# A change to a kernel

A Trainium2 kernel in Tile. Each change is traced through the code before it is run; then its result is given, and at the end why.

## The inputs

The reference program's inputs, by name, type and shape:

~~~text
L0_attn_a_x: float32 [4, 512, 256]
L0_attn_a_qkv_w: float32 [16, 48]
L0_attn_a_conv_w0: float32 [8, 1, 3, 3]
L0_attn_a_conv_b0: float32 [8]
L0_attn_a_conv_w1: float32 [8, 1, 3, 3]
L0_attn_a_conv_b1: float32 [8]
L0_attn_a_proj_w: float32 [16, 16]
L0_attn_a_proj_b: float32 [16]
L0_attn_a_ln_w: float32 [16]
L0_attn_a_ln_b: float32 [16]
L0_attn_b_w_qkv: float32 [768, 256]
L0_attn_b_b_qkv: float32 [768]
L0_ffn_gate_W_packed: int32 [2048, 128]
L0_ffn_gate_scales: float32 [2048, 8]
L0_ffn_up_W_packed: int32 [2048, 128]
L0_ffn_up_scales: float32 [2048, 8]
L0_ffn_down_W_packed: int32 [256, 1024]
L0_ffn_down_scales: float32 [256, 64]
~~~

## The kernel

This version passes the check below. Parts that the changes do not touch are left out, as marked.

~~~python
from contextlib import ExitStack
import numpy as np
import concourse.bass as bass
import concourse.tile as tile
from concourse import mybir
from concourse.masks import make_identity
from concourse._compat import with_exitstack
F32 = mybir.dt.float32
F16 = mybir.dt.float16
I32 = mybir.dt.int32
AF = mybir.ActivationFunctionType
ALU = mybir.AluOpType
AX = mybir.AxisListType
P = 128
B, H, W = 4, 512, 256
C = 16
HEADS, HD = 16, 16
MLP = 2048
NH = MLP // P
EPS = 1e-5
MASK = -1e30
def bcast(ap, axis, n):
    shape = list(ap.shape)
    shape.insert(axis, n)
    return ap.unsqueeze(axis).broadcast_to(shape)
# ... lines 26 to 51 left out
):
    nc = tc.nc
    PE_ONLY = {mybir.EngineType.PE}
    const = ctx.enter_context(tc.tile_pool(name="const", bufs=1, side="left"))
    wpool = ctx.enter_context(tc.tile_pool(name="wffn", bufs=1, side="left"))
    dram = ctx.enter_context(tc.tile_pool(name="dram", bufs=2, space=bass.MemoryType.DRAM))
    side = ctx.enter_context(tc.tile_pool(name="ps2", bufs=2, space=bass.MemoryType.PSUM))
    single = ctx.enter_context(tc.tile_pool(name="ps1", bufs=1, space=bass.MemoryType.PSUM))
    fbank = ctx.enter_context(tc.tile_pool(name="ps3", bufs=3, space=bass.MemoryType.PSUM))
    def pair(name):
        return side.tile([P, 2, 512], F32, tag="pair", name=name)
    def one(name):
        return single.tile([P, 512], F32, tag="one", name=name)
    ident = const.tile([P, P], F32, name="ident")
    make_identity(nc, ident)
    mhalf = const.tile([P, 8], F32, name="mhalf")
    nc.vector.memset(mhalf, -0.5)
    X = [const.tile([P, 4, W], F32, name=f"X{b}") for b in range(B)]
    Wf = {
        name: [[wpool.tile([P, 512], F32, name=f"{name}{par}_{q}") for q in range(4)] for par in range(2)]
        for name in ("g", "u", "d")
    }
    def inv_root(dst, var, scale=1.0):
        n = dst.shape[-1]
        nc.gpsimd.tensor_scalar(dst, var, scale, EPS, ALU.mult, ALU.add)
        nc.gpsimd.tensor_tensor(dst, dst, mhalf[:, 0:n], ALU.pow)
    def newton_root(y, var, t, scale):
        nc.vector.tensor_scalar(var, var, scale, EPS, ALU.mult, ALU.add)
        nc.vector.tensor_scalar(t.bitcast(I32), var.bitcast(I32), 1, None, ALU.logical_shift_right)
        nc.vector.tensor_scalar(y.bitcast(I32), t.bitcast(I32), -1.0, float(0x5F3759DF), ALU.mult, ALU.add)
        for _ in range(3):
            nc.vector.tensor_tensor(t, y, y, ALU.mult)
            nc.vector.scalar_tensor_tensor(t, t, -0.5, var, ALU.mult, ALU.mult)
            nc.vector.scalar_tensor_tensor(y, t, 1.5, y, ALU.add, ALU.mult)
    def window_consts(aw):
        c = {}
        wrep = aw.tile([P, 48], F32, name="wrep")
        nc.scalar.dma_start(out=wrep, in_=qkv_w.unsqueeze(0).broadcast_to([8, C, 48]))
        prep = aw.tile([P, C], F32, name="prep")
        nc.scalar.dma_start(out=prep, in_=proj_w.unsqueeze(0).broadcast_to([8, C, C]))
        sh = aw.tile([P, 3, 8], F32, name="sh")
        nc.scalar.dma_start(out=sh, in_=shift)
        cw = aw.tile([P, 2, 3, 3, 8], F32, name="cw")
        for k, src in enumerate((conv_w0, conv_w1)):
            nc.scalar.dma_start(
                out=cw[:, k].rearrange("p a b c -> p (a b c)"), in_=src.broadcast_to([P, 72])
            )
        lnw = aw.tile([P, C], F32, name="lnw")
        nc.gpsimd.dma_start(out=lnw, in_=ln_w.broadcast_to([P, C]))
        lnb = aw.tile([P, 4], F32, name="lnb")
        for c4 in range(4):
            nc.gpsimd.dma_start(
                out=lnb[32 * c4 : 32 * c4 + 32, :],
                in_=ln_b.rearrange("o (i c) -> o i c", c=4)[:, :, c4].broadcast_to([32, 4]),
            )
        cbcol = aw.tile([C, 1], F32, name="cbcol")
        for k in range(2):
            nc.gpsimd.dma_start(
                out=cbcol[8 * k : 8 * k + 8, :], in_=conv_b[:, 64 * k : 64 * k + 8].rearrange("o c -> c o")
            )
        pbrow = aw.tile([1, C], F32, name="pbrow")
        nc.gpsimd.dma_start(out=pbrow, in_=proj_b)
        ones = aw.tile([C, P], F32, name="ones")
        nc.vector.memset(ones, 1.0)
        halves = aw.tile([P, 64, 2], F32, name="halves")
        iv = ident.rearrange("p (n t) -> p n t", t=2)
        nc.vector.tensor_tensor(halves[:, :, 0], iv[:, :, 0], iv[:, :, 1], ALU.add)
        nc.vector.tensor_scalar(halves[:, :, 0], halves[:, :, 0], 0.5, None, ALU.mult)
        nc.vector.tensor_copy(halves[:, :, 1], halves[:, :, 0])
        c.update(lnb=lnb, halves=halves.rearrange("p n t -> p (n t)"))
        yield c
        bw = aw.tile([P, 7, 8, 8], F32, name="bw")
        groups = wrep.rearrange("p (g d) -> p g d", d=8)
        for g0, g1, dst in ((0, 4, bw[:, 0:4].rearrange("p g d j -> p g j d")), (4, 6, bw[:, 4:6])):
            nc.vector.tensor_tensor(
                dst, bcast(bcast(sh[:, 1, :], 1, g1 - g0), 3, 8), bcast(groups[:, g0:g1], 2, 8), ALU.mult
            )
        wc = aw.tile([P, 2, 3, 8], F32, name="wc")
        nc.vector.tensor_tensor(wc[:, 0], cw[:, 0, 1, :, :], bcast(wrep[:, 32:40], 1, 3), ALU.mult)
        nc.vector.tensor_tensor(wc[:, 1], cw[:, 1, :, 1, :], bcast(wrep[:, 40:48], 1, 3), ALU.mult)
        def spread(dst, mask, w8):
            nc.vector.tensor_tensor(dst, bcast(mask, 2, 8), bcast(w8, 1, 8), ALU.mult)
        spread(bw[:, 6], sh[:, 1, :], wc[:, 0, 1, :])
        for t in (0, 2):
            near = aw.tile([P, 8, 8], F32, name=f"near{t}")
            spread(near, sh[:, t, :], wc[:, 0, t, :])
            nc.vector.tensor_tensor(bw[:, 6], bw[:, 6], near, ALU.add)
        taps = aw.tile([P, 3, 8, 8], F32, name="taps")
        for t in range(3):
            spread(taps[:, t], sh[:, 1, :], wc[:, 1, 2 - t, :])
        c.update(bw=bw.rearrange("p g j d -> p (g j d)"), taps=taps.rearrange("p t j d -> p (t j d)"))
        yield c
        pm = aw.tile([P, 1], F32, name="pm")
        nc.vector.tensor_reduce(pm, prep, AX.X, ALU.add)
        nc.vector.tensor_scalar(pm, pm, 1.0 / C, None, ALU.mult)
        nc.vector.tensor_scalar(prep, prep, pm, None, ALU.subtract)
        pw = aw.tile([P, 8, C], F32, name="pw")
        nc.vector.tensor_tensor(
            pw.rearrange("p j (c i) -> p j c i", c=4),
            bcast(bcast(sh[:, 1, :], 2, 4), 3, 4),
            bcast(prep.rearrange("p (i c) -> p c i", c=4), 1, 8),
            ALU.mult,
        )
        bm = aw.tile([1, 1], F32, name="bm")
        nc.vector.tensor_reduce(bm, pbrow, AX.X, ALU.add)
        nc.vector.tensor_scalar(bm, bm, 1.0 / C, None, ALU.mult)
        nc.vector.tensor_scalar(pbrow, pbrow, bm, None, ALU.subtract)
        cbm = aw.tile([C, P], F32, name="cbm")
        nc.vector.tensor_scalar(cbm, ones, cbcol, None, ALU.mult)
        ps = one("pbp")
        nc.tensor.matmul(ps[:, 0:C], cbm, prep[0:C, :], start=True, stop=False)
        nc.tensor.matmul(ps[:, 0:C], ones[0:1, :], pbrow, start=False, stop=True)
        pb = aw.tile([P, C], F32, name="pb")
        nc.vector.tensor_copy(pb.rearrange("p (c i) -> p c i", c=4), ps[:, 0:C].rearrange("p (i c) -> p c i", c=4))
        lnp = aw.tile([P, C], F32, name="lnp")
        nc.vector.tensor_copy(lnp.rearrange("p (c i) -> p c i", c=4), lnw.rearrange("p (i c) -> p c i", c=4))
        c.update(lnw=lnp, pb=pb, pw=pw.rearrange("p j c -> p (j c)"))
        yield c
    def window_load(a2, b, eng=None, after=None):
        xa = a2.tile([P, 8, P], F32, tag="xa", name=f"xa{b}")
        for s in range(8):
            ins = (nc.sync if s % 2 == 0 else eng or nc.sync).dma_start(
                out=xa[:, s, :],
                in_=x[b].rearrange("(i s r) (h w) -> s i (r h) w", s=8, r=4, h=2)[s],
            )
            if after:
                queue_behind(ins, after)
        return xa
    def rows_load(b):
        nc.sync.dma_start(out=X[b], in_=x[b].rearrange("(i p) w -> p i w", p=P))
    def window_front(a1, a2, c, b, y, state):
        mv = a1.tile([P, 8, 2], F32, tag="mv", name=f"mva{b}")
        for s in range(8):
            st = a2.tile([P, 6], F32, tag="st", name=f"sta{b}_{s}")
            nc.vector.bn_stats(st, y[:, s, :])
            nc.vector.bn_aggr(mv[:, s, :], st)
        yield 3.5
        ps = one(f"pm{b}")
        mm = ps[:, 0:16].rearrange("p (s t) -> p s t", t=2)
        nc.tensor.matmul(ps[:, 0:16], c["halves"], mv.rearrange("p s t -> p (s t)"), start=True, stop=True)
        mean = a1.tile([P, 8], F32, tag="mean", name=f"mean{b}")
        nc.vector.tensor_scalar(mean, mm[:, :, 0], -1.0, None, ALU.mult)
        off = a1.tile([P, 8], F32, tag="off", name=f"off{b}")
        nc.vector.tensor_tensor(off, mv[:, :, 0], mean, ALU.add)
        nc.vector.tensor_tensor(off, off, off, ALU.mult)
        nc.vector.tensor_tensor(off, off, mm[:, :, 1], ALU.add)
        rs = a1.tile([P, 8], F32, tag="rs", name=f"rsa{b}")
        inv_root(rs, off)
        nc.vector.tensor_tensor(mean, mean, rs, ALU.mult)
        for s in range(8):
            nc.scalar.activation(
                y[:, s, :], y[:, s, :], AF.Identity, bias=mean[:, s : s + 1], scale=rs[:, s : s + 1]
            )
        yield 5.5
        yield 3.0
        if b > 1:
            yield 3.0
        ps = pair(f"yTp{b}")
        for s in range(8):
            nc.tensor.transpose(ps[:, s // 4, (s % 4) * P : (s % 4 + 1) * P], y[:, s, :], ident)
        yT = a1.tile([P, 8, P], F32, tag="yT", name=f"yT{b}")
        nc.scalar.copy(yT.rearrange("p s q -> p (s q)"), ps.rearrange("p a q -> p (a q)"))
        yield 1.5
        T = a2.tile([P, 8, 8, 8, 8], F32, tag="T", name=f"T{b}")
        lp = one(f"lepe{b}")
        for u in range(4):
            ps = pair(f"qkv{b}_{u}")
            for a in range(2):
                s = 2 * u + a
                nc.tensor.matmul(ps[:, a, 0:448], yT[:, s, :], c["bw"], start=True, stop=True)
                t0, t1 = (1 if s == 0 else 0), (2 if s == 7 else 3)
                nc.tensor.matmul(
                    lp[:, (s - 1 + t0) * 64 : (s - 1 + t1) * 64],
                    yT[:, s, :],
                    c["taps"][:, t0 * 64 : t1 * 64],
                    start=s == 0,
                    stop=s == 7,
                    skip_group_check=True,
                )
            nc.scalar.copy(
                T[:, 0:7, 2 * u : 2 * u + 2].rearrange("p g a j d -> p g a (j d)"),
                ps[:, :, 0:448].rearrange("p a (g e) -> p g a e", g=7),
            )
            yield 0.5
        nc.scalar.copy(T[:, 7].rearrange("p s j d -> p (s j d)"), lp)
        state[b] = (y, T)
    def window_parts(a1, a2, c, b, state):
        y, T = state[b]
        att = a1.tile([P, 8, 8, C], F32, tag="att", name=f"att{b}")
        state[b] = (y, att)
        tmp, got, es = {}, {}, {}
        def half(hf):
            return slice(4 * hf, 4 * hf + 4)
        def flat(t):
            return t.rearrange("p a b c -> p (a b c)")
        def bank(kind, br):
            if (kind, br) not in got:
                got[kind, br] = fbank.tile([P, 512], F32, tag="ps", name=f"{kind}{b}_{br}")
            return got[kind, br]
        def pile(dst, parts):
            for n, part in enumerate(parts):
                nc.tensor.matmul(dst, ident, part, start=n == 0, stop=n == len(parts) - 1)
        def fold(part, dst, last):
            for n in (4, 2):
                nc.vector.tensor_tensor(part(0, n), part(0, n), part(n, 2 * n), ALU.add)
            if last is None:
                nc.vector.tensor_tensor(dst, part(0, 1), part(1, 2), ALU.add)
            else:
                nc.vector.tensor_tensor(part(0, 1), part(0, 1), part(1, 2), ALU.add)
                nc.vector.tensor_tensor(dst, part(0, 1), last, ALU.add)
        def products(br, hf):
            t = a1.tile([P, 4, 8, 64], F32, tag="tmp", bufs=2, name=f"tq{b}_{br}_{hf}")
            if br == 0:
                ins = nc.vector.tensor_tensor(
                    t.rearrange("p s d (k q) -> p (s d) k q", k=8),
                    bcast(T[:, 0, half(hf)].rearrange("p s d q -> p (s d) q"), 2, 8),
                    bcast(T[:, 2, half(hf)].rearrange("p s d k -> p (s d) k"), 3, 8),
                    ALU.mult,
                )
                tmp["s", br, hf] = lambda d0, d1: t[:, :, d0:d1]
            else:
                ins = nc.vector.tensor_tensor(
                    t,
                    bcast(flat(T[:, 1]), 1, 4),
                    bcast(T[:, 3, half(hf)].rearrange("p k d j -> p k (d j)"), 2, 8),
                    ALU.mult,
                )
                tmp["s", br, hf] = lambda d0, d1: t.rearrange("p k s e -> p (k s) e")[:, :, 8 * d0 : 8 * d1]
            return ins
        def scores_here(br, hf):
            if hf == 0:
                got["sc", br] = a1.tile([P, 8, 64], F32, tag="sc", name=f"sc{b}_{br}")
            dst = got["sc", br][:, half(hf)]
            if br == 0:
                dst = dst.unsqueeze(2)
            else:
                dst = dst.rearrange("p k (s j) -> p (k s) j", j=8)
            fold(tmp["s", br, hf], dst, None)
        def scores_piled(br, hf):
            part = tmp["s", br, hf]
            dst = bank("sc", br)[:, 256 * hf : 256 * hf + 256]
            pile(dst, [part(d, d + 1) if br else part(d, d + 1)[:, :, 0] for d in range(8)])
            if hf:
                got["sc", br] = got["sc", br].rearrange("p (a n) -> p a n", a=8)
                got["piled", br] = True
        def peak(br):
            sc = got["sc", br]
            mx = a1.tile([P, 64], F32, tag="mx", name=f"mx{b}_{br}")
            sx = sc
            if ("piled", br) in got:
                sx = a1.tile([P, 8, 64], F32, tag="sc", name=f"sx{b}_{br}")
            if br == 0:
                sv, sxv = (t.rearrange("p s (k j) -> p s k j", k=8) for t in (sc, sx))
                mv = mx.rearrange("p (s j) -> p s j", j=8)
                nc.vector.tensor_reduce(mv, sv.rearrange("p s k j -> p s j k"), AX.X, ALU.max)
                nc.vector.tensor_tensor(sxv, sv, bcast(mv, 2, 8), ALU.subtract)
            else:
                nc.vector.tensor_reduce(mx, sc.rearrange("p k n -> p n k"), AX.X, ALU.max)
                nc.vector.tensor_tensor(sx, sc, bcast(mx, 1, 8), ALU.subtract)
            e = es[br] = a2.tile([P, 8, 8, 8], F32, tag="ek", name=f"ek{b}_{br}")
            nc.scalar.activation(flat(e), sx.rearrange("p a n -> p (a n)"), AF.Exp, scale=8.0 ** -0.5)
        def total_here(br):
            sm = got["sm", br] = a1.tile([P, 64], F32, tag="sm", name=f"sm{b}_{br}")
            order = "p s k j -> p s j k" if br == 0 else "p k s j -> p s j k"
            nc.vector.tensor_reduce(sm.rearrange("p (s j) -> p s j", j=8), es[br].rearrange(order), AX.X, ALU.add)
        def total_piled(br):
            got["sm", br] = one(f"sm{b}_{br}")[:, 0:64]
            pile(got["sm", br], [es[br][:, :, k] if br == 0 else es[br][:, k] for k in range(8)])
        def shares(br):
            e = es[br]
            inv = a1.tile([P, 8, 8], F32, tag="inv", name=f"inv{b}_{br}")
            nc.vector.reciprocal(inv.rearrange("p s j -> p (s j)"), got["sm", br])
            nc.vector.tensor_tensor(e, e, bcast(inv, 2, 8) if br == 0 else bcast(inv, 1, 8), ALU.mult)
        def weighted(br, hf):
            e = es[br]
            t = a1.tile([P, 4, 8, 64] if br == 0 else [P, 8, 4, 64], F32, tag="tmp", bufs=2, name=f"tv{b}_{br}_{hf}")
            if br == 0:
# ... lines 329 to 334 left out
                tmp["v", br, hf] = lambda k0, k1: t[:, :, k0:k1]
            else:
                nc.vector.tensor_tensor(
                    t.rearrange("p k s (j d) -> p k (s j) d", d=8),
# ... lines 339 to 344 left out
        def values_here(br, hf):
            dst = att[:, half(hf), :, 8 * br : 8 * br + 8]
            part = tmp["v", br, hf]
            for n in (4, 2, 1):
                nc.vector.tensor_tensor(part(0, n), part(0, n), part(n, 2 * n), ALU.add)
            nc.vector.tensor_tensor(
                dst, part(0, 1)[:, :, 0].rearrange("p s (j d) -> p s j d", d=8), T[:, 6 + br, half(hf)], ALU.add
            )
        def values_piled(br, hf):
            part = tmp["v", br, hf]
            dst = bank("va", br)[:, 256 * hf : 256 * hf + 256]
            pile(dst, [part(k, k + 1)[:, :, 0] for k in range(8)])
        def take_piled(br, hfs):
            rows = slice(4 * hfs[0], 4 * hfs[-1] + 4)
            nc.vector.tensor_tensor(
                att[:, rows, :, 8 * br : 8 * br + 8],
                bank("va", br)[:, 64 * rows.start : 64 * rows.stop].rearrange("p (s j d) -> p s j d", j=8, d=8),
                T[:, 6 + br, rows],
                ALU.add,
            )
# ... lines 365 to 368 left out
        )
    def window_middle(a1, a2, c, b, state):
        w = window_parts(a1, a2, c, b, state)
        for br in range(2):
            for hf in range(2):
                ins = w["products"](br, hf)
                if br == 0:
                    queue_behind(ins, state[b - 1, "moved"] if hf == 0 else state[f"f{b - 1}"])
                w["scores_here"](br, hf)
                yield 4.6
            w["peak"](br)
            yield 1.4
        for br in range(2):
            w["total_here"](br)
            w["shares"](br)
            yield 2.3
            for hf in range(2):
                w["weighted"](br, hf)
                w["values_here"](br, hf)
                yield 5.1
    def window_back(a1, a2, c, b, state):
        y, att = state[b]
        attf = att.rearrange("p s j c -> p s (j c)")
        zx = a1.tile([P, 4, W], F32, tag="yT", name=f"zx{b}")
        ss = a1.tile([P, 2, 32], F32, tag="ss", name=f"ss{b}")
        prs = {}
        def project(hf):
            n = f"{b}_{hf}"
            pss = pair(f"aTp{n}")
            ps = pss[:, 0, :]
            for s in range(4):
                nc.tensor.transpose(ps[:, s * P : (s + 1) * P], attf[:, 4 * hf + s], ident)
            aT = a1.tile([P, 4, P], F32, tag="aT", name=f"aT{n}")
            nc.scalar.copy(aT.rearrange("p s q -> p (s q)"), ps)
            yield 1.2
            ps = pss[:, 1, :]
            for s in range(4):
                nc.tensor.matmul(ps[:, s * P : (s + 1) * P], aT[:, s, :], c["pw"], start=True, stop=True)
            yield 0.0
            pr = prs[hf] = a2.tile([P, 32, C], F32, tag="pr", name=f"pr{n}")
            nc.vector.tensor_tensor(pr, ps.rearrange("p (n c) -> p n c", c=C), bcast(c["pb"], 1, 32), ALU.add)
            sq = a2.tile([P, 32, C], F32, tag="sq", name=f"sqa{n}")
            nc.scalar.activation(sq, pr, AF.Square)
            nc.vector.tensor_tensor(pr, pr, bcast(c["lnw"], 1, 32), ALU.mult)
            nc.vector.tensor_reduce(ss[:, hf], sq, AX.X, ALU.add)
            yield 1.8
        def turn():
            root = a1.tile([P, 2, 64], F32, tag="root", name=f"root{b}")
            newton_root(root[:, 0], ss.rearrange("p a n -> p (a n)"), root[:, 1], 1.0 / C)
            zs = []
            for hf in range(2):
                pr = prs[hf]
                nc.vector.tensor_tensor(pr, pr, bcast(root[:, 0, 32 * hf : 32 * hf + 32], 2, C), ALU.mult)
                z = a2.tile([P, 8, C, 4], F32, tag="sq", name=f"z{b}_{hf}")
                nc.vector.tensor_tensor(
                    z.rearrange("p j (c i) s -> p s j c i", c=4),
                    pr.rearrange("p (s j) (c i) -> p s j c i", s=4, c=4),
                    y[:, 4 * hf : 4 * hf + 4].rearrange("p s (j i c) -> p s j c i", j=8, c=4),
                    ALU.add,
                )
                zs.append(z)
            state[b, "z"] = zs
            yield 5.0
        def move():
            zd = dram.tile([4, 16, 16, 128], F32, tag="zd", name=f"zd{b}")
            pss = [pair(f"zT{b}_{k}") for k in range(2)]
            zss = [a1.tile([64, 8, 2, 64], F32, tag=("zs", "att")[k], name=f"zs{k}_{b}") for k in range(2)]
            copies = (nc.scalar.copy, nc.vector.tensor_copy)
            for hf in range(2):
                z = state[b, "z"][hf]
                for k in range(2):
                    at = slice(64 * k, 64 * k + 64)
                    for j in range(8):
                        nc.tensor.transpose(
                            pss[k][0:64, hf, 64 * j : 64 * j + 64],
                            z[at, j].rearrange("p c s -> p (c s)"),
                            ident[at, at],
                        )
                    ins = copies[k](
                        zss[k][:, :, hf].rearrange("q n (t j) -> q j n t", j=8),
                        pss[k][0:64, hf, :].rearrange("q (j n t) -> q j n t", j=8, n=8),
                    )
            state[b, "moved"] = ins.ins.name
            for k in range(2):
                nc.sync.dma_start(
                    out=zd.rearrange("c m n e -> (c m) (n e)")[:, 1024 * k : 1024 * k + 1024],
                    in_=zss[k].rearrange("q n h e -> q (n h e)"),
                )
            for c4 in range(4):
                ins = nc.sync.dma_start(
                    out=zx[32 * c4 : 32 * c4 + 32].rearrange("n i (s e) -> n (i s) e", s=4),
                    in_=zd[c4].rearrange("m n (h e) -> (n h) m e", h=2),
                )
            state[b, "sent"] = ins.ins.name
        def add():
            for i in range(4):
                ins = nc.vector.scalar_tensor_tensor(
                    X[b][:, i, :], zx[:, i, :], c["lnb"][:, i : i + 1], X[b][:, i, :], ALU.add, ALU.add
                )
            state["due"] = ins.ins.name
        return project, turn, move, add
    def dequant(take, temp):
        mats = {"g": (gate_p, gate_s), "u": (up_p, up_s), "d": (down_p, down_s)}
        for at, n in enumerate(("g0", "u0", "g1", "u1", "d0", "d1", "g2", "u2", "g3", "u3", "d2", "d3")):
# ... lines 473 to 479 left out
            w = temp.tile([P, 512], I32, tag="dw", name=f"dw{n}")
# ... lines 481 to 493 left out
    def norm_rows(pool, b, name, out, first=4.5):
        xb = X[b]
        mv = pool.tile([P, 4, 2], F32, tag="mv", name=f"mv_{name}")
        for i in range(4):
            st = pool.tile([P, 6], F32, tag="st", name=f"st_{name}_{i}")
            nc.vector.bn_stats(st, xb[:, i, :])
            nc.vector.bn_aggr(mv[:, i, :], st)
        rs = pool.tile([P, 4], F32, tag="rs", name=f"rs_{name}")
        inv_root(rs, mv[:, :, 1])
        xT = pool.tile([P, 2, 512], F32, tag="xT", name=f"xT_{name}", bufs=3)
        ps = pair(f"xTp_{name}")
        for i in range(4):
            xn = pool.tile([P, 2, P], F32, tag="xn", name=f"xn_{name}_{i}", bufs=4)
            ins = nc.vector.tensor_scalar(
                xn,
                xb[:, i, :].rearrange("p (j par) -> p par j", par=2),
                mv[:, i, 0:1],
                rs[:, i : i + 1],
                ALU.subtract,
                ALU.mult,
            )
            state[name] = ins.ins.name
            yield first if i == 0 else 0.6
            for par in range(2):
                nc.tensor.transpose(ps[:, par, i * P : (i + 1) * P], xn[:, par, :], ident)
        nc.scalar.copy(xT, ps)
        out.append(xT)
        yield 1.3
    def behind_due(ins):
        if "due" in state:
            queue_behind(ins, state["due"])
    def ffn(pool, ipool, b, xT, name, tanh, last):
        for half in range(2):
            inter = []
            for n in range(8 * half, 8 * half + 8):
                q, o = n // 4, (n % 4) * P
                pg = fbank.tile([P, 512], F32, tag="ps", name=f"pg_{name}_{n}")
                for par in range(2):
                    nc.tensor.matmul(
                        pg, Wf["g"][par][q][:, o : o + P], xT[:, par, :], start=par == 0, stop=par == 1
                    )
                gs = pool.tile([P, 512], F32, tag="gs", name=f"gs_{name}_{n}")
                if tanh:
                    nc.scalar.copy(gs, pg)
                    g2 = pool.tile([P, 512], F32, tag="g2", name=f"g2_{name}_{n}")
                    nc.scalar.activation(g2, gs, AF.Square, scale=0.044715 ** 0.5)
                    nc.vector.scalar_tensor_tensor(g2, g2, 1.0, gs, ALU.add, ALU.mult)
                    nc.scalar.activation(g2, g2, AF.Tanh, scale=0.7978845608028654)
                else:
                    nc.scalar.activation(gs, pg, AF.Gelu_apprx_tanh)
                yield
                pu = fbank.tile([P, 512], F32, tag="ps", name=f"pu_{name}_{n}")
                for par in range(2):
                    nc.tensor.matmul(
                        pu, Wf["u"][par][q][:, o : o + P], xT[:, par, :], start=par == 0, stop=par == 1
                    )
                it = ipool.tile([P, 512], F32, tag="it", name=f"it_{name}_{n}")
                if tanh:
                    gu = pool.tile([P, 512], F32, tag="gu", name=f"gu_{name}_{n}")
                    nc.vector.scalar_tensor_tensor(gu, pu, 0.5, gs, ALU.mult, ALU.mult)
                    nc.vector.scalar_tensor_tensor(it, g2, 1.0, gu, ALU.add, ALU.mult)
                else:
                    behind_due(nc.vector.tensor_tensor(it, pu, gs, ALU.mult))
                inter.append(it)
                yield
            for i in range(4):
                po = fbank.tile([P, 512], F32, tag="ps", name=f"po_{name}_{half}_{i}")
# ... lines 561 to 575 left out
    def causal_consts(bc, c):
        wqk_t = bc.tile([P, 2, 2, HEADS, HD], F32, name="wqk_t")
        wv_t = bc.tile([P, 2, 256], F32, name="wv_t")
        nc.sync.dma_start(out=wv_t, in_=wv)
        bv_t = bc.tile([P, 256], F32, name="bv_t")
        nc.scalar.dma_start(out=bv_t, in_=bv.broadcast_to([P, 256]))
        bias_t = bc.tile([P, 512], F32, name="bias_t")
        rt = bc.tile([P, 4, 4, 32], F32, name="rt")
        mask = bc.tile([P, 512], F32, name="mask")
        queue_behind(nc.vector.memset(mask, 0.0), state["f3"])
        nc.gpsimd.affine_select(
            out=mask[:, 384:512], in_=mask[:, 384:512], pattern=[[-1, P]], compare_op=ALU.is_ge,
            fill=MASK, base=0, channel_multiplier=1,
        )
        sq = bc.tile([P, 4, HEADS, 32], F32, name="sq")
        queue_behind(nc.vector.memset(sq, 0.0), state["f3"])
        sk = [bc.tile([P, HEADS, 32], F32, name=f"sk{i}") for i in range(2)]
# ... lines 593 to 595 left out
        V = bc.tile([P, 4, HEADS, 32], F32, name="V")
        queue_behind(nc.vector.memset(V, 0.0), state["f3"])
        nc.vector.memset(V[:, :, :, HD : HD + 1], 1.0)
        with tc.tile_pool(name="prep", bufs=1, side="left") as prep_pool:
            rows = prep_pool.tile([32, 4, 512], F32, name="rope_rows")
            nc.sync.dma_start(out=rows, in_=rope[0:32])
            brow = prep_pool.tile([1, 2, HEADS, HD], F32, name="brow")
            for kind in range(2):
                for g in range(4):
                    (nc.sync if kind == 0 else nc.scalar).dma_start(
                        out=brow[:, kind, 4 * g : 4 * g + 4, :],
                        in_=bqk[:, 2 * kind, g : g + 1].rearrange("(h r) o -> o h r", h=4)[:, :, 0:HD],
                    )
            raw = []
            for kind in range(2):
                w = prep_pool.tile([P, 2, HEADS, 32], F32, name=f"wraw{kind}")
                (nc.sync if kind == 0 else nc.scalar).dma_start(
                    out=w.rearrange("p a h d -> p a (h d)"), in_=wqk[:, 2 * kind]
                )
                raw.append(w)
            one_row = prep_pool.tile([1, P], F32, name="one_row")
# ... lines 617 to 619 left out
            yield 6
            ps = one("ropeT")
            for kind in range(4):
                for i in range(4):
# ... lines 624 to 629 left out
            yield 1
            ps = one("biasT")
            nc.tensor.matmul(ps, one_row, brow.rearrange("p k h d -> p (k h d)"), start=True, stop=True)
            nc.vector.tensor_copy(bias_t, ps)
        c.update(wqk=wqk_t, wv=wv_t, bv=bv_t, bias=bias_t, rt=rt, mask=mask, sq=sq, sk=sk, V=V)
    def causal_attention(b1, b2, b4, c, b, xT):
        sq, sk, v, rt = c["sq"], c["sk"], c["V"], c["rt"]
        qT = b1.tile([P, 4, 512], F32, tag="qT", name=f"qT{b}")
        kT = b1.tile([P, 4, 512], F32, tag="kT", name=f"kT{b}")
        def project(i):
            ps = pair(f"qkv_b{b}_{i}")
            rows = slice(i * P, (i + 1) * P)
            for par in range(2):
                nc.tensor.matmul(
                    ps[:, 0, :], xT[:, par, rows], c["wqk"][:, :, par], start=par == 0, stop=par == 1
                )
            for par in range(2):
                nc.tensor.matmul(
                    ps[:, 1, 0:256], xT[:, par, rows], c["wv"][:, par, :], start=par == 0, stop=par == 1
                )
            qb = b2.tile([P, 2, HEADS, HD], F32, tag="qb", name=f"qb{b}_{i}")
            nc.vector.tensor_tensor(qb.rearrange("p k h d -> p (k h d)"), ps[:, 0, :], c["bias"], ALU.add)
            nc.vector.tensor_tensor(
                v[:, i, :, 0:HD],
                ps[:, 1, 0:256].rearrange("p (h d) -> p h d", d=HD),
                c["bv"].rearrange("p (h d) -> p h d", d=HD),
                ALU.add,
            )
            for kind, dst in ((0, sq[:, i]), (1, sk[i % 2])):
                cos, sin = rt[:, 2 * kind, i, 0:HD], rt[:, 2 * kind + 1, i, 0:HD]
                turned = b4.tile([P, HEADS, 2, 8], F32, tag="turned", name=f"turned{b}_{i}_{kind}")
                for half in range(2):
                    nc.gpsimd.tensor_tensor(
                        turned[:, :, half],
                        qb[:, kind, :, 8 - 8 * half : 16 - 8 * half],
                        bcast(sin[:, 8 * half : 8 * half + 8], 1, HEADS),
                        ALU.mult,
                    )
                straight = b2.tile([P, HEADS, HD], F32, tag="straight", name=f"straight{b}_{i}_{kind}")
                nc.vector.tensor_tensor(straight, qb[:, kind], bcast(cos, 1, HEADS), ALU.mult)
                nc.vector.tensor_tensor(
                    dst[:, :, 0:HD], straight, turned.rearrange("p h a d -> p h (a d)"), ALU.add
                )
        def turn(i):
            rows = slice(i * P, (i + 1) * P)
            ps = pair(f"qkT{b}_{i}")
            for kind, src in ((0, sq[:, i]), (1, sk[i % 2])):
                flat = src.rearrange("p h d -> p (h d)")
                for g in range(4):
                    nc.tensor.transpose(ps[:, kind, g * P : (g + 1) * P], flat[:, g * P : (g + 1) * P], ident)
            nc.scalar.copy(qT[:, :, rows], ps[:, 0, :].rearrange("p (g q) -> p g q", g=4))
            nc.scalar.copy(kT[:, :, rows], ps[:, 1, :].rearrange("p (g q) -> p g q", g=4))
# ... lines 682 to 689 left out
        def maxima(g, tiles):
            pss = [pair(f"s{b}_{tiles[0]}_{g}_{k}") for k in range(2)]
            at = 0
            places = []
# ... lines 694 to 706 left out
            for hl in range(4):
                for i, at, n in places:
                    h = 4 * g + hl
                    junk = b2.tile([P, 512], F32, tag="junk", name=f"junk{b}_{i}_{h}")
# ... lines 711 to 720 left out
        def again(g):
            ps = pair(f"qmT{b}_{g}")[:, 0, :]
            for i in range(4):
                nc.tensor.transpose(
                    ps[:, i * P : (i + 1) * P], sq[:, i, 4 * g : 4 * g + 4].rearrange("p h d -> p (h d)"), ident
                )
            nc.scalar.copy(qT[:, g, :], ps)
        es = {}
        def weights(g, tiles):
            pss = [pair(f"sT{b}_{g}_{tiles[0]}_{k}") for k in range(2)]
            at = 0
            for kt in tiles:
# ... lines 733 to 743 left out
            for k in range(2):
                e = b4.tile([P, 2, 512], F32, tag="e", name=f"e{b}_{g}_{tiles[0]}_{k}")
                nc.scalar.activation(e[:, :, 0:at], pss[k][:, :, 0:at], AF.Exp)
                nd = len(tiles)
                diag = e.rearrange("p a (t q) -> p a t q", t=2)[:, :, 0:nd, 0:P]
                nc.gpsimd.affine_select(
                    out=diag, in_=diag, pattern=[[0, 2], [0, nd], [1, P]],
                    compare_op=ALU.is_ge, fill=0.0, base=0, channel_multiplier=-1,
# ... lines 752 to 757 left out
        def values(g, tiles):
            if tiles[0] == 0:
                outs[g] = one(f"o{b}_{g}")
            for kt in tiles:
                n = 512 - kt * P
# ... lines 763 to 765 left out
                    nc.tensor.matmul(
                        outs[g][h0 : h0 + 32, kt * P : 512],
                        v[:, kt, 4 * g + hl, :],
                        e[:, hl % 2, at : at + n],
                        start=kt == 0,
                        stop=kt == 3,
                    )
            if tiles[-1] == 3:
                oT = b2.tile([P, 512], F32, tag="oT", name=f"oT{b}_{g}")
                nc.vector.tensor_copy(oT, outs[g])
                outs[g] = oT
        def finish(g):
            ps = pair(f"ob{b}_{g}")[:, 0, :]
            for i in range(4):
                nc.tensor.transpose(ps[:, i * P : (i + 1) * P], outs[g][:, i * P : (i + 1) * P], ident)
            got = ps.rearrange("p (i h d) -> p i h d", i=4, h=4)
            inv = b2.tile([P, 4, 4], F32, tag="inv", name=f"inv{b}_{g}")
            nc.vector.reciprocal(inv, got[:, :, :, HD])
            o = b2.tile([P, 4, 4, HD], F32, tag="o", name=f"on{b}_{g}")
            for i in range(4):
                nc.vector.tensor_tensor(o[:, i], got[:, i, :, 0:HD], bcast(inv[:, i], 2, HD), ALU.mult)
            xg = X[b][:, :, g * 64 : (g + 1) * 64]
            nc.gpsimd.tensor_tensor(xg, xg, o.rearrange("p i h d -> p i (h d)"), ALU.add)
        by_query = (((0, 1), 4.1), ((2,), 2.9), ((3,), 3.5))
        by_key = (((0,), 1.7), ((1,), 1.4), ((2, 3), 1.4))
        for tiles, us in by_query:
            maxima(0, tiles)
            yield us
        again(0)
        yield 0.9
        for g in range(4):
            for k in range(3):
                if g < 3:
                    maxima(g + 1, by_query[k][0])
                    yield by_query[k][1]
                weights(g, by_key[k][0])
                if k:
                    values(g, by_key[k - 1][0])
                yield by_key[k][1]
            if g < 3:
                again(g + 1)
            values(g, by_key[2][0])
            yield 1.2
            finish(g)
        yield 2.5
    def weave(main, work, share):
        with tc.manual_schedule(engines=PE_ONLY):
            owed = 0.0
            for w in work:
                owed += w * share
                while owed >= 1.72:
                    owed -= 1.72
                    next(main, None)
            for _ in main:
                pass
    def queue_behind(ins, name):
        tc.add_manual_dep(
            ins.ins, name,
            mybir.DependencyInfo(mybir.DependencyClass.NoSync, mybir.DependencyReason.DATA),
            reason="issue order",
        )
    def last_on(engine):
        return next(i for i in reversed(nc.cur_bb.bb.instructions) if i.engine == engine)
    def drain(work):
        for _ in work:
            pass
    def scaled(work, by):
        for w in work:
            yield w * by
    def along(work, other):
        for w in work:
            yield w + next(other, 0.0)
        for w in other:
            yield w
    def between(work, other):
        for w in work:
            yield w
            next(other, None)
        yield from other
    got, state = [], {}
    with ExitStack() as left:
        aw = left.enter_context(tc.tile_pool(name="aw", bufs=1, side="left"))
        a1 = left.enter_context(tc.tile_pool(name="a1", bufs=1, side="left"))
        a2 = left.enter_context(tc.tile_pool(name="a2", bufs=2, side="left"))
        f1 = ctx.enter_context(tc.tile_pool(name="f1", bufs=2, side="right"))
        i1 = ctx.enter_context(tc.tile_pool(name="i1", bufs=10, side="right"))
        def take(dt, name, early, k):
            pool, tag = (i1, "it") if early else (f1, ("g2", "gu")[k])
            return pool.tile([P, 512], dt, tag=tag, name=name)
        xa = window_load(a2, 0, nc.scalar)
        made = window_consts(aw)
        words = dequant(take, a1)
        with tc.manual_schedule(engines={mybir.EngineType.PE, mybir.EngineType.DVE}):
            wconst = next(made)
            front = window_front(a1, a2, wconst, 0, xa, state)
            next(front)
            next(front)
            next(made)
            next(words)
            next(words)
            next(front)
            next(front)
            rows_load(0)
            drain(front)
            y1 = window_load(a2, 1)
            rows_load(1)
            w = window_parts(a1, a2, wconst, 0, state)
            w["products"](0, 0)
            w["scores_piled"](0, 0)
            w["products"](0, 1)
            w["scores_piled"](0, 1)
            next(made)
            next(words)
            w["products"](1, 0)
            w["scores_piled"](1, 0)
            w["peak"](0)
            w["total_piled"](0)
            w["products"](1, 1)
            w["scores_piled"](1, 1)
            w["shares"](0)
            w["weighted"](0, 0)
            w["values_piled"](0, 0)
            w["peak"](1)
            w["total_piled"](1)
            w["weighted"](0, 1)
            w["values_piled"](0, 1)
            w["shares"](1)
            w["weighted"](1, 0)
            w["values_piled"](1, 0)
            w["take_piled"](0, (0, 1))
            w["weighted"](1, 1)
            w["take_piled"](1, (0,))
            project, turn, move, add = window_back(a1, a2, wconst, 0, state)
            first, second = project(0), project(1)
            next(first)
            w["values_here"](1, 1)
            next(first)
            next(second)
            next(first)
            next(second)
            next(second)
            drain(turn())
            move()
            after = [last_on(mybir.EngineType.SP)]
            next(words)
            next(words)
            add()
            drain(norm_rows(f1, 0, "f0", got))
            del state["due"]
        after += [last_on(eng) for eng in (mybir.EngineType.DVE, mybir.EngineType.Activation)]
        for ins in after:
            left.enter_context(tc.issue_after(ins))
        def beside_window(b):
            middle = window_middle(a1, a2, wconst, b, state)
            other = iter(())
            if b == 1:
                yield from scaled(window_front(a1, a2, wconst, 1, y1, state), 0.6)
                middle = along(middle, words)
            if b + 1 < B:
                xa = window_load(a2, b + 1, None, state[b - 1, "sent"])
                other = window_front(a1, a2, wconst, b + 1, xa, state)
                rows_load(b + 1)
            yield from between(scaled(middle, 0.6 if b == 1 else 1.15), other)
            project, turn, move, add = window_back(a1, a2, wconst, b, state)
            for hf in range(2):
                yield from project(hf)
            yield from turn()
            move()
            yield 8.0
            add()
            yield from norm_rows(f1, b, f"f{b}", got, 7.5)
            del state["due"]
        for b in range(3):
            weave(ffn(f1, i1, b, got[b], f"f{b}", False, False), beside_window(b + 1), 1.0)
    bc = ctx.enter_context(tc.tile_pool(name="bc", bufs=1, side="left"))
    cc, got2, mine, mem = {}, [], [], {}
    def beside_causal(b):
        if b == 0:
            yield from causal_consts(bc, cc)
            mem["b1"] = ctx.enter_context(tc.tile_pool(name="b1", bufs=1, side="left"))
            mem["b2"] = ctx.enter_context(tc.tile_pool(name="b2", bufs=2, side="left"))
            mem["b4"] = ctx.enter_context(tc.tile_pool(name="b4", bufs=4, side="left"))
            yield from norm_rows(f1, b, f"b{b}", mine)
        yield from causal_attention(mem["b1"], mem["b2"], mem["b4"], cc, b, mine[b])
        yield from norm_rows(f1, b, f"s{b}", got2)
        if b + 1 < B:
            yield from norm_rows(f1, b + 1, f"b{b + 1}", mine, 0.6)
    weave(ffn(f1, i1, 3, got[3], "f3", True, False), beside_causal(0), 0.85)
    for b in range(3):
        weave(ffn(f1, i1, b, got2[b], f"s{b}", True, True), beside_causal(b + 1), 0.9)
    weave(ffn(f1, i1, 3, got2[3], "s3", False, True), iter(()), 1.0)
def _constants():
    p = np.arange(P)[:, None, None] // C
    t = np.arange(3)[None, :, None]
    j = np.arange(8)[None, None, :]
    shift = (p == j + t - 1).astype(np.float32)
    inv = (1.0 / 10000.0 ** (np.arange(0, HD, 2, dtype=np.float32) / np.float32(HD))).astype(np.float32)
    ang = np.arange(H, dtype=np.float32)[None, :] * inv[:, None]
    cos, sin = np.cos(ang).astype(np.float32), np.sin(ang).astype(np.float32)
    rope = np.zeros((4, 32, 4, H), np.float32)
    norm = np.float32(0.25)
    for half, sign in ((0, -1.0), (1, 1.0)):
        d = slice(8 * half, 8 * half + 8)
        rope[:, d, 2] = cos
        rope[:, d, 3] = np.float32(sign) * sin
        rope[:, d, 0] = norm * cos
        rope[:, d, 1] = np.float32(sign) * norm * sin
    return shift, rope.reshape(P, 4, H)
def _lay_out(inp):
    asc = np.ascontiguousarray
    got = {n[3:]: np.asarray(v) for n, v in inp.items()}
    w = got["attn_b_w_qkv"].reshape(HEADS, 3, HD, W)
    bias = got["attn_b_b_qkv"].reshape(HEADS, 3, HD)
    turn = np.r_[8:16, 0:8]
    wqk = np.zeros((4, HEADS, 32, W), np.float32)
    bqk = np.zeros((4, HEADS, 32), np.float32)
    for kind in range(2):
        wqk[2 * kind, :, :HD] = w[:, kind]
        wqk[2 * kind + 1, :, :HD] = w[:, kind][:, turn]
        bqk[2 * kind, :, :HD] = bias[:, kind]
        bqk[2 * kind + 1, :, :HD] = bias[:, kind][:, turn]
    wqk = wqk.reshape(4, HEADS * 32, P, 2).transpose(2, 0, 3, 1)
    bqk = bqk.reshape(4, 4, P).transpose(2, 0, 1)
    wv = w[:, 2].reshape(HEADS * HD, P, 2).transpose(1, 2, 0)
    bv = bias[:, 2].reshape(1, HEADS * HD)
    def hidden(a):
        return asc(a.reshape(8, P, 2, -1).transpose(3, 0, 2, 1).reshape(-1, MLP))
    conv_b = np.concatenate([np.tile(got["attn_a_conv_b0"], 8), np.tile(got["attn_a_conv_b1"], 8)])
    return {
        "x": asc(got["attn_a_x"]),
        "qkv_w": asc(got["attn_a_qkv_w"]),
        "conv_w0": asc(got["attn_a_conv_w0"].transpose(1, 2, 3, 0).reshape(1, 72)),
        "conv_w1": asc(got["attn_a_conv_w1"].transpose(1, 2, 3, 0).reshape(1, 72)),
        "conv_b": asc(conv_b.reshape(1, P)),
        "proj_w": asc(got["attn_a_proj_w"]),
        "proj_b": asc(got["attn_a_proj_b"].reshape(1, C)),
        "ln_w": asc(got["attn_a_ln_w"].reshape(1, C)),
        "ln_b": asc(got["attn_a_ln_b"].reshape(1, C)),
        "wqk": asc(wqk),
        "bqk": asc(bqk),
        "wv": asc(wv),
        "bv": asc(bv),
        "gate_p": hidden(got["ffn_gate_W_packed"]),
        "gate_s": hidden(got["ffn_gate_scales"]),
        "up_p": hidden(got["ffn_up_W_packed"]),
        "up_s": hidden(got["ffn_up_scales"]),
        "down_p": asc(got["ffn_down_W_packed"].T.reshape(8, P, W).transpose(1, 0, 2).reshape(P, MLP)),
        "down_s": asc(got["ffn_down_scales"].T.reshape(8, 8, W).transpose(1, 0, 2).reshape(8, MLP)),
    }
def kernel(**inputs):
    import concourse.bacc as _bacc
    import concourse.tile as _tile
    from concourse import mybir as _mybir
    from concourse.bass_utils import run_bass_kernel_spmd as _run
    laid = _lay_out(inputs)
    laid["shift"], laid["rope"] = _constants()
    nc = _bacc.Bacc("TRN2", target_bir_lowering=False, num_devices=1)
    arrays, args = {}, []
    for name, a in laid.items():
        arrays[f"in_{name}_dram"] = a
        args.append(nc.dram_tensor(f"in_{name}_dram", a.shape, _mybir.dt.from_np(a.dtype), kind="ExternalInput").ap())
    args.append(nc.dram_tensor("out_0_dram", (B, H, W), _mybir.dt.float32, kind="ExternalOutput").ap())
    with _tile.TileContext(nc) as tc:
        hybrid_kernel(tc, *args)
    r = _run(nc, [arrays], core_ids=[0])
    return r.results[0]["out_0_dram"]
~~~

## The check

Each version is built for the chip and then run in the instruction-level simulator with its race detector on. The run must end, and the outputs must be finite and agree with the reference within bounds. A version can fail by a data race, a semaphore race, a deadlock, NaN or inf, wrong values, a read of memory that it has not written, or a refusal by the build. The simulator fills memory that was never written with NaN and refuses most reads of bytes that still belong to an earlier tile. Tile gives a tile its slot at its first write; tiles of one tag take their slots in the order in which the code first writes them, while other ready work may be reordered; a deadlock over slots is found when the kernel is built. The race detector takes semaphore waits and drains, with what follows from them, as order. Queue order serves between TensorE's matmuls and transposes, except in the row-tile case below; on another engine it does not order a compute instruction's write after an earlier compute instruction's read, whatever the distance. It also counts as data races, when nothing orders them, two engines on one PSUM bank and 32-partition quadrant, reads included; two matmuls from different row tiles of one tiling mode into one bank and quadrant; and two Pool instructions in which different Q7 cores both read or both write the same 16 partitions, the cores being counted from each operand's start partition. A wait on an engine's compute instruction covers its earlier compute instructions. Most reads of SBUF or PSUM bytes last written under another tensor's name are refused, padding included.

## Change 1, to the kernel above

~~~diff
--- before.py
+++ after.py
@@ -186,7 +186,7 @@
             nc.vector.bn_stats(st, y[:, s, :])
             nc.vector.bn_aggr(mv[:, s, :], st)
         yield 3.5
-        ps = one(f"pm{b}")
+        ps = pair(f"pm{b}")[:, 0] if b == 1 else one(f"pm{b}")
         mm = ps[:, 0:16].rearrange("p (s t) -> p s t", t=2)
         nc.tensor.matmul(ps[:, 0:16], c["halves"], mv.rearrange("p s t -> p (s t)"), start=True, stop=True)
         mean = a1.tile([P, 8], F32, tag="mean", name=f"mean{b}")
@@ -197,7 +197,7 @@
         nc.vector.tensor_tensor(off, off, mm[:, :, 1], ALU.add)
         rs = a1.tile([P, 8], F32, tag="rs", name=f"rsa{b}")
         inv_root(rs, off)
-        nc.vector.tensor_tensor(mean, mean, rs, ALU.mult)
+        (nc.gpsimd if b == 1 else nc.vector).tensor_tensor(mean, mean, rs, ALU.mult)
         for s in range(8):
             nc.scalar.activation(
                 y[:, s, :], y[:, s, :], AF.Identity, bias=mean[:, s : s + 1], scale=rs[:, s : s + 1]
@@ -209,7 +209,10 @@
         ps = pair(f"yTp{b}")
         for s in range(8):
             nc.tensor.transpose(ps[:, s // 4, (s % 4) * P : (s % 4 + 1) * P], y[:, s, :], ident)
-        yT = a1.tile([P, 8, P], F32, tag="yT", name=f"yT{b}")
+        if b == 1:
+            yT = f1.tile([P, 8, P], F32, tag="xT", name=f"yT{b}", bufs=3)
+        else:
+            yT = a1.tile([P, 8, P], F32, tag="yT", name=f"yT{b}")
         nc.scalar.copy(yT.rearrange("p s q -> p (s q)"), ps.rearrange("p a q -> p (a q)"))
         yield 1.5
         T = a2.tile([P, 8, 8, 8, 8], F32, tag="T", name=f"T{b}")
@@ -865,9 +868,10 @@
             next(words)
             next(front)
             next(front)
+            next(words)
             rows_load(0)
             drain(front)
-            y1 = window_load(a2, 1)
+            ahead = window_front(a1, a2, wconst, 1, window_load(a2, 1), state)
             rows_load(1)
             w = window_parts(a1, a2, wconst, 0, state)
             w["products"](0, 0)
@@ -875,19 +879,20 @@
             w["products"](0, 1)
             w["scores_piled"](0, 1)
             next(made)
-            next(words)
             w["products"](1, 0)
             w["scores_piled"](1, 0)
             w["peak"](0)
             w["total_piled"](0)
             w["products"](1, 1)
             w["scores_piled"](1, 1)
+            next(ahead)
             w["shares"](0)
             w["weighted"](0, 0)
             w["values_piled"](0, 0)
             w["peak"](1)
             w["total_piled"](1)
             w["weighted"](0, 1)
+            next(ahead)
             w["values_piled"](0, 1)
             w["shares"](1)
             w["weighted"](1, 0)
@@ -904,8 +909,11 @@
             next(first)
             next(second)
             next(second)
+            for _ in range(4):
+                next(ahead)
             drain(turn())
             move()
+            drain(ahead)
             after = [last_on(mybir.EngineType.SP)]
             next(words)
             next(words)
@@ -919,13 +927,12 @@
             middle = window_middle(a1, a2, wconst, b, state)
             other = iter(())
             if b == 1:
-                yield from scaled(window_front(a1, a2, wconst, 1, y1, state), 0.6)
                 middle = along(middle, words)
             if b + 1 < B:
                 xa = window_load(a2, b + 1, None, state[b - 1, "sent"])
                 other = window_front(a1, a2, wconst, b + 1, xa, state)
                 rows_load(b + 1)
-            yield from between(scaled(middle, 0.6 if b == 1 else 1.15), other)
+            yield from between(scaled(middle, 0.85 if b == 1 else 1.15), other)
             project, turn, move, add = window_back(a1, a2, wconst, b, state)
             for hf in range(2):
                 yield from project(hf)
~~~

### Trace

**Step 1. Inventory.**
- Front, hunk 1: for b == 1, `ps` becomes `pair("pm1")[:, 0]` (tag "pair", 2 slots of 2 banks) in place of tag "one" (1 bank).
- Hunk 2: for b == 1, `mean *= rs` runs on gpsimd.
- Hunk 3: yT1 moves from a1 tag "yT" (1 slot) to f1 tag "xT" (`bufs=3`), shape [P, 8, P].
- Main block: the third `next(words)` moves ahead of `rows_load(0)`, and `y1` is replaced by the generator `ahead`.
- `next(ahead)` is called once before `shares(0)`, once before `values_piled(0, 1)` and four times before `turn()`. `drain(ahead)` follows `move()`.
- `beside_window(1)`: the front is removed, and the middle's factor goes from 0.6 to 0.85.

**Step 2. Does the generator reach its end, and what does each call emit?** For b = 1 the yields are 3.5, 5.5, 3.0, 1.5 and four of 0.5, eight in all; `if b > 1` is skipped. Call 1 emits the statistics. Call 2 emits the pm1 matmul, scaling and activations. Call 3 emits nothing, call 4 yTp1 and yT1, call 5 u=0 and call 6 u=1. The drain emits u=2, u=3, the T[:, 7] copy and `state[b] = (y, T)`. No bare `next` runs past the end. `window_middle` is a generator, so its read of state[1] comes when `beside_window(1)` runs, after that assignment.

**Step 3. Names and input.** `window_load(a2, 1)` is evaluated when `ahead` is made, so the xa1 DMAs are emitted where they were and precede the first `bn_stats`. No printed line still uses `y1`. `f1` is a local of the enclosing function, assigned before `next(ahead)`, and the b = 0 front never evaluates it.

**Step 4. pm1.** A pair tile is [P, 2, 512], so `[:, 0]` is [P, 512] and `ps[:, 0:16]` rearranges as before. The matmul has `start=True` and writes exactly the 16 columns that are read. Its readers are three DVE operations, and gpsimd gets only SBUF `off`, `rs` and `mean`, so the rule that Pool cannot touch PSUM holds. The pair order is yTp0, qkv0_0..3, pm1, aTp0_0, aTp0_1, yTp1, qkv1_0, qkv1_1, zT0_0, zT0_1, qkv1_2, qkv1_3.

**Step 5. Can the two pair slots deadlock under the manual PE and DVE order?** aTp0_1 needs pm1's slot or an earlier one; pm1's DVE reads sit before every `project` operation. yTp1 needs aTp0_0, whose last reader is the `pr` add emitted by the third `next(first)`. qkv1_0 needs aTp0_1, read by the third `next(second)`, also earlier. zT0_0 and zT0_1 are both open in `move`, and need qkv1_0 and qkv1_1, which are released by `nc.scalar.copy` into T. Those copies depend only on their own matmuls and on T1's slot. qkv1_2 and qkv1_3 follow the zT copies. Every wait points back in program order.

**Step 6. Tag "one".** lepe1 is first written in call 5 and stays open through `turn` and `move` until the T[:, 7] copy. Does anything in between take "one"? `turn` uses no PSUM and `move` uses only `pair`. Earlier holders are pm0, lepe0, pbp, sm0_0 and sm0_1; the last reader of sm0_1 is the reciprocal in `shares(1)`, well before call 5. A pm1 left on "one" would have stood between sm0_0 and sm0_1; it no longer does.

**Step 7. Accumulation in lepe1 across `move`.** s = 0 starts the group over columns 0:128, and s = 1..7 run with `start=False`. The transposes and qkv matmuls in between clear bits only in their own banks, since, as the Trainium skill's "PSUM — Partial Sum Buffer" states, a clear covers the 2 KiB bank being written and no other. Column block 2 is first reached at s = 1 with clear bits, so it overwrites; s = 7 writes blocks 6 and 7. The sum survives the interruption.

**Step 8. yT1.** [P, 8, P] and [P, 2, 512] are both 4096 bytes, so tag "xT" does not grow. In allocation order yT1, f0 and f1 fill three slots; f2 takes the one that yT1's last u=3 matmul frees. f3, b0 and s0 then reuse the slots of f0, f1 and f2, each after its ffn. The old tag matters too: zx0 uses a1 "yT" and is first written in `move`. yT1 being elsewhere, zx0 follows yT0 there, and yT2 follows zx0, which `add()` has read.

**Step 9. Other a1 and a2 tags.** mva1, mean1, off1 and rs1 follow b = 0's tiles, whose readers ended before T0. T0 and T1 fill both "T" slots; T2 comes in the later front, after T0's last use. xa0 and xa1 fill both "xa" slots, and xa2 is loaded after `turn` has read y0. att0 passes to zs1_0 as before, while att1 is not made until the middle.

**Step 10. The gpsimd product.** `inv_root` writes rs on Pool; the product reads rs and mean and writes mean over the same 128 partitions and 8 columns. Each Q7 core reads only its own sixteen partitions, so the cross-core hazard in the Trainium skill's "GPSIMD Engine Reference" does not arise. mean's DVE write and the ACT bias reads cross engines through tracked tiles, so semaphores are generated.

**Step 11. Weights against ffn 0.** Is a Wf tile read before it is emitted? Five `next(words)` still precede the weave. Work credited to ffn was 9.3 + 0.6·S and is now 0.85·S, S being the middle's cumulative work with dequant's yields. The new credit trails until S passes about 37. If one yield covers one name, seven remain and all are emitted by the seventh middle step, before its credit. The six earlier steps carry 21.2 of middle work, about 18 after scaling, roughly ten ffn steps; d2 and d3 are needed only after some forty. Dequant's yields add to this, but the body of `dequant` is left out, so its yield values cannot be checked.

**Step 12. Moved words call and queue marks.** The order among words calls is unchanged; printed tags "dw", "it", "g2" and "gu" are not used by the front. Its remaining lines are unseen. `after` on SP still picks the last DMA of `move`, because the front issues none. state[0, "moved"] and "sent" keep their instructions.

**Step 13. Weighing.** No printed line gives a fault. The riskiest new access is lepe1, held open on the single "one" bank across `move()`; it is closed by `pss = [pair(...)]`, which keeps the transposes elsewhere, and by `drain(ahead)` directly after. The remaining doubt is the hidden dequant pacing. The forecast is that the version passes.

Verdict before the run: it passes the check (chance of passing: 88 in 100).

### Result

The version passed the check.

## Why change 1 passed

A near version deadlocked:

~~~text
DeadlockException: Deadlock detected!
Tile pm1_437 (needed by I-438, InstMatmult from kernel.py::191) is waiting for a slot of tag 'one' of pool 'ps1' (bufs=1); all of that tag's slots are held by sm0_1_426.
If the tiles on a line above must be live at the same time, raise bufs= for their tag or give some of them another tag.
  line 1035, in kernel: with _tile.TileContext(nc) as tc:
~~~

From that version to this one:

~~~diff
--- before.py
+++ after.py
@@ -187,5 +187,5 @@
             nc.vector.bn_aggr(mv[:, s, :], st)
         yield 3.5
-        ps = one(f"pm{b}")
+        ps = pair(f"pm{b}")[:, 0] if b == 1 else one(f"pm{b}")
         mm = ps[:, 0:16].rearrange("p (s t) -> p s t", t=2)
         nc.tensor.matmul(ps[:, 0:16], c["halves"], mv.rearrange("p s t -> p (s t)"), start=True, stop=True)
~~~

The change pulls the b = 1 front into the main block. There the second `next(ahead)` emits the pm1 matmul and its DVE reads after `w["total_piled"](1)`, which writes sm0_1 in tag "one", and before `w["shares"](1)`, whose reciprocal is sm0_1's last reader. This block fixes PE and DVE order with `manual_schedule`.

With pm1 also on "one" (`bufs=1`), the pm1 matmul waits for sm0_1's slot. The DVE operations that read pm1 wait for that matmul, and the reciprocal that would free sm0_1 stands behind them on DVE. The near version's message names the slot half: pm1_437, needed by I-438, waits for tag 'one', held by sm0_1_426. The DVE half is read from the printed order.

The line `ps = pair(f"pm{b}")[:, 0] if b == 1 else one(f"pm{b}")` breaks the cycle: pm1 takes a "pair" slot whose earlier user, qkv0_2 by the printed order, has been copied out by ScalarE. Before the change, pm1 could use "one" because the front ran in `beside_window(1)`, after `shares(1)`. The rule is one slot per tag with `bufs=1` under a fixed engine order; it comes from the code and the message.

On a chip. No chip run of this version is shown, and a pass in the simulator leaves that open.

The trace in hindsight. Steps 5 and 6 decide the case: pair waits point backwards, and pm1 is off "one". Step 6 is false in one sentence, "would have stood between sm0_0 and sm0_1": pm1 is emitted after sm0_1 is written and before its reciprocal in `shares(1)`. Step 4 is also false in its count: two DVE operations read `mm`, the `tensor_scalar` into `mean` and the add of `mm[:, :, 1]` into `off`, not three, and gpsimd also reads `mhalf`, which is in SBUF, so its conclusion stands. For step 6, the true position is what makes the move necessary; the trace thus named the protecting change but missed the cycle, and step 13 ranked lepe1 as riskiest instead. Step 11 rests partly on the left-out dequant body and assumes one yield per name; steps 4 and 12 also assume its hidden lines take no pair tile or front tag. The pass settles those doubts for this build and simulator run. The recounted 8 yields, 9.3, 37 and 21.2 hold.

To carry over. When a generator's work is moved earlier under a manual engine order, place each first write in a `bufs=1` tag against the current holder's last reader, and check whether that reader is queued behind an operation that needs the new tile.
